# A change to a kernel

A Trainium2 kernel in raw Bass. Each change is traced through the code before it is run; then its result is given, and at the end why.

## The inputs

From the reference program:

~~~python
kernel_name = 'mk_recurrent_d2_jaxref_r8_ea5fa5'
~~~

The reference program's inputs, by name, type and shape:

~~~text
L0_attn_x: float32 [2, 512, 512]
L0_ffn_gate_w: float32 [512, 8]
L0_ffn_up_w: float32 [512, 1024]
L0_ffn_down_w: float32 [1024, 512]
L0_ffn_fc1_w: float32 [512, 256]
L0_ffn_fc2_w: float32 [256, 512]
L0_ffn_expert_w: float32 [256, 256]
L0_ffn_ln_gamma: float32 [512]
L0_ffn_ln_beta: float32 [512]
L1_attn_norm_w: float32 [512]
L1_attn_in_proj_w: float32 [18560, 512]
L1_attn_conv_w: float32 [10240, 4]
L1_attn_conv_b: float32 [10240]
L1_attn_dt_bias: float32 [128]
L1_attn_A_log: float32 [128]
L1_attn_Dp: float32 [128]
L1_attn_gnorm_w: float32 [8192]
L1_attn_out_proj_w: float32 [512, 8192]
L1_ffn_gate_q: int32 [1792, 512]
L1_ffn_gate_s: float32 [1792, 4]
L1_ffn_up_q: int32 [1792, 512]
L1_ffn_up_s: float32 [1792, 4]
L1_ffn_down_q: int32 [512, 1792]
L1_ffn_down_s: float32 [512, 14]
~~~

## The kernel

This version passes the check below. Parts that the changes do not touch are left out, as marked.

~~~python
from contextlib import ExitStack
import concourse.bass as bass
from concourse import mybir
F32 = mybir.dt.float32
U32 = mybir.dt.uint32
I32 = mybir.dt.int32
F32R = mybir.dt.float32r
ALU = mybir.AluOpType
ACT = mybir.ActivationFunctionType
P = 128
T = 1024
NT = T // P
D = 512
KD = D // P
NB = 2
SEQ = T // NB
TB = SEQ // P
TOPK = 6
EPS = 1e-5
UP = 1024
KU = UP // P
LAT = 256
KL = LAT // P
NE = 8
HEADS = 128
HP = 64
GROUPS = 8
NST = 128
HG = HEADS // GROUPS
CG = HG * HP
KC = CG // P
DI = HEADS * HP
CONV = 4
INT = 1792
KI = INT // P
GU = 2 * KD * P
TURN_STEP = 6
GROUP_N = 3 * NT * HG + 4 * HG
class Sems:
    def __init__(self, nc, ctx):
        self.nc, self.ctx = nc, ctx
    def __call__(self, name):
        return self.ctx.enter_context(self.nc.semaphore(name))
def chain_on(eng, sem):
    n = [0]
    def link(ins):
        n[0] += 1
        ins.then_inc(sem, 1)
        eng.wait_ge(sem, n[0])
    return link
def three_passes(nc, dst, l_hi, l_lo, r_hi, r_lo, start, stop):
    nc.tensor.matmul(dst, l_hi, r_hi, start=start, stop=False)
    nc.tensor.matmul(dst, l_hi, r_lo, start=False, stop=False)
    return nc.tensor.matmul(dst, l_lo, r_hi, start=False, stop=stop)
def layer0(nc, a, x1, x1_mv, ident, x1_dram, x1_stored, table):
    with ExitStack() as ctx:
        sem = Sems(nc, ctx)
        def sb(name, shape, dt=F32):
            return ctx.enter_context(nc.sbuf_tensor(name, shape, dt))
# ... lines 60 to 102 left out
        ps_a = ctx.enter_context(nc.psum_tensor("ps_a", [P, 4, 512], F32))
        ps_d = ctx.enter_context(nc.psum_tensor("ps_d", [P, 4, 512], F32))
# ... lines 105 to 135 left out
        A_N, D_N = 2 * KD + KU + 2 * KL, 3 * TB
        def a_dft(n, m): return NT + A_N * n + m
        def a_up(n, m): return NT + A_N * n + KD + m
        def a_lat(n, m): return NT + A_N * n + KD + KU + m
        def a_exo(n, m): return NT + A_N * n + KD + KU + KL + m
        def a_rout(n, t): return NT + A_N * n + KD + KU + 2 * KL + t
        def d_corr(n, t): return D_N * n + t
        def d_log(n, t): return D_N * n + TB + t
        def d_shared(n, t): return D_N * n + 2 * TB + t
# ... lines 145 to 173 left out
            def turn(eng_sem, i, base=4):
                if i >= base:
                    pe.wait_ge(eng_sem, i - base + 1)
# ... lines 177 to 253 left out
        def up_hi(act, k):
            nc.scalar.activation(upw_hi[:, k, :], upw[:, k, :], ACT.Copy).then_inc(up_hi_ready, 1)
# ... lines 256 to 319 left out
        def _(dve):
            link = chain_on(dve, dve_chain)
            def xn_rest(t):
                c = slice(t * P, (t + 1) * P)
                dve.wait_ge(act_took, t + 1)
                nc.vector.tensor_tensor(xnT_lo[:, :, c], ps_a[:, t % 4, :].rearrange("p (k c) -> p k c", k=KD),
                                        xnT_hi[:, :, c].bitcast(F32), ALU.subtract).then_inc(xn_lo_ready, 1)
            for t in range(NT):
                dve.wait_ge(x_loaded[t], 16)
                link(nc.vector.bn_stats(stats[:, t, :], x1[:, t, :]))
                link(nc.vector.bn_aggr(mv[:, t, :], stats[:, t, :]))
                nc.vector.tensor_scalar(mv[:, t, 1:2], mv[:, t, 1:2], EPS, None, ALU.add).then_inc(var_ready, 1)
            dve.wait_ge(std_ready, 1)
            link(nc.vector.reciprocal(rstd[:], std[:]))
# ... lines 334 to 430 left out
def layer1_inputs(nc, a, xn, mv, x1_stored, ident, ones, h_hi, h_lo, group_dram, acs_dram, g_dram):
    with ExitStack() as ctx:
        sem = Sems(nc, ctx)
        def sb(name, shape, dt=F32):
            return ctx.enter_context(nc.sbuf_tensor(name, shape, dt))
# ... lines 436 to 469 left out
        ps = ctx.enter_context(nc.psum_tensor("m_ps", [P, 8, 512], F32))
# ... lines 471 to 515 left out
        def g_store(sp, j):
            sp.wait_ge(g_ready, j + 1)
            sp.dma_start(g_dram[:, j, :], g[:, j % 4, :]).then_inc(g_stored[j % 4], 16)
        def pe_gate_up(pe, m):
            pe.wait_ge(gu_lo_ready, m + 1)
            for n in range(NB):
                if m:
                    pe.wait_ge(inner_ready[n], m)
                for part in range(2):
                    for k in range(KD):
                        at = slice((part * KD + k) * P, (part * KD + k + 1) * P)
                        c = slice(n * SEQ, (n + 1) * SEQ)
                        mm = three_passes(nc, ps[:, 2 * n + part, :], gu_hi[:, m % 2, at], gu_lo[:, m % 2, at],
                                          xn_hi[:, k, c], xn_lo[:, k, c], k == 0, k == KD - 1)
                mm.then_inc(gate_up_done[n], 1)
        def pe_down(pe, i):
# ... lines 532 to 543 left out
            mm.then_inc(down_done, 1)
        def pe_turn(src, first):
            for t in range(NT):
                mm = nc.tensor.transpose(ps[:, first + t // 4, (t % 4) * P:(t % 4 + 1) * P],
                                         src[:, t * P:(t + 1) * P], ident[:])
            mm.then_inc(turned, 1)
        def act_gate_up(act, m):
            act.wait_ge(gu_scaled, m + 1)
            if m >= 2:
                act.wait_ge(gate_up_done[NB - 1], m - 1)
            nc.scalar.activation(gu_hi[:, m % 2, :], gu_w[:, m % 2, :], ACT.Copy).then_inc(gu_hi_ready, 1)
        def act_down(act, i):
            act.wait_ge(d_scaled, i + 1)
            if i >= 2:
                act.wait_ge(down_done, i - 1)
            nc.scalar.activation(d_hi[:, i % 2, :], d_w[:, i % 3, :], ACT.Copy).then_inc(d_hi_ready, 1)
        def act_in(act, i):
            n = i // KI
            act.wait_ge(inner_ready[n], i % KI + 1)
            if i >= 2:
                act.wait_ge(down_done, i - 1)
            nc.scalar.activation(in_hi[:, i % 2, :], gated[:, 0, :] if n == 0 else inner1[:, i % KI, :],
                                 ACT.Copy).then_inc(in_hi_ready, 1)
        def act_out(act, j):
            act.wait_ge(down_done, KI * (j // TB + 1))
            if j >= 4:
                act.wait_ge(g_stored[j % 4], 16 * (j // 4))
            bank = j + 4 if j < TB else j - TB
            nc.scalar.activation(g[:, j % 4, :], ps[:, bank, :], ACT.Silu).then_inc(g_ready, 1)
        def act_exp(act, n):
            act.wait_ge(v_ready, n + 1)
            if n:
                act.wait_ge(acs_ready, n * TB)
            nc.scalar.activation(av, v[:, n, :], ACT.Abs).then_inc(act_chain, 1)
            act.wait_ge(act_chain, n + 1)
            nc.scalar.activation(e, av, ACT.Exp, scale=-1.0).then_inc(e_ready, 1)
        def act_decay(act, n):
            for t in range(n * TB, (n + 1) * TB):
                act.wait_ge(acs_ready, t + 1)
                last = acs[:, (t + 1) * P - 1:(t + 1) * P]
                ins = nc.scalar.activation(decay[:, t * P:(t + 1) * P], acs[:, t * P:(t + 1) * P], ACT.Exp,
                                           bias=last, scale=-1.0)
            ins.then_inc(decay_ready, 1)
            for i, t in enumerate((n * TB + 1, n * TB + 2)):
                ins = nc.scalar.activation(lastdecay[:, 2 * n + i:2 * n + i + 1],
                                           acs[:, (t + 1) * P - 1:(t + 1) * P], ACT.Exp)
            ins.then_inc(decay_ready, 1)
        def dve_log_terms(link, n):
            dve = nc.vector
            dve.wait_ge(e_ready, n + 1)
            dve.tensor_scalar(u1, e, 1.0, None, ALU.add).then_inc(u1_ready, 1)
            dve.wait_ge(u1_ready, n + 1)
            link(dve.tensor_scalar(av, u1, -1.0, None, ALU.add))
            link(dve.tensor_scalar(z, av, 0.0, None, ALU.is_equal))
            link(dve.tensor_tensor(av, av, z, ALU.add))
            link(dve.reciprocal(step, av))
            link(dve.tensor_tensor(step, step, e, ALU.mult))
            link(dve.tensor_tensor(z, z, e, ALU.mult))
# ... lines 602 to 615 left out
        def dve_decay(n):
            dve, c = nc.vector, slice(n * SEQ, (n + 1) * SEQ)
            dve.wait_ge(decay_ready, 2 * (n + 1))
            dve.tensor_tensor(decay[:, c], decay[:, c], dt[:, c], ALU.mult).then_inc(dd_ready, 1)
            for i in (2 * n, 2 * n + 1):
                dve.tensor_scalar(diag[:, i, :], ident[:], lastdecay[:, i:i + 1], None,
                                  ALU.mult).then_inc(diag_ready, 1)
        def dve_group():
            def banks(b):
                return ps[:, b:b + 2, :].rearrange("p b (t g h) -> p (b t) g h", t=4, g=GROUPS)
            def part(i):
                return group[:, :, i * NT * HG:(i + 1) * NT * HG].rearrange("p g (t h) -> p t g h", t=NT)
            dve = nc.vector
            for i, (at, bank) in enumerate(((0, 0), (2, 2), (1, 0))):
                dve.wait_ge(turned, i + 1)
                dve.tensor_copy(part(at), banks(bank)).then_inc(group_ready, 1)
            dve.wait_ge(turned, 4)
            dve.tensor_copy(group[:, :, 3 * NT * HG:].rearrange("p g (c h) -> p c g h", c=4),
                            ps[:, 2, :].rearrange("p (c g h) -> p c g h", c=4, g=GROUPS)).then_inc(group_ready, 1)
        def dve_in_lo(dve, i):
            dve.wait_ge(in_hi_ready, i + 1)
            nc.vector.tensor_tensor(in_lo[:, i % 2, :], gated[:, 0, :] if i < KI else inner1[:, i % KI, :],
                                    in_hi[:, i % 2, :].bitcast(F32), ALU.subtract).then_inc(in_lo_ready, 1)
        def dve_scale_gate_up(dve, m):
            dve.wait_ge(gu_loaded[m % 2], 32 * (m // 2 + 1))
            nc.vector.tensor_tensor(gu_w[:, m % 2, :], gu_q[:, m % 2, :], gu_w[:, m % 2, :],
                                    ALU.mult).then_inc(gu_scaled, 1)
        def dve_scale_down(dve, i):
            dve.wait_ge(d_loaded[i % 3], 32 * (i // 3 + 1))
            nc.vector.tensor_tensor(d_w[:, i % 3, :], d_q[:, i % 3, :], d_w[:, i % 3, :],
                                    ALU.mult).then_inc(d_scaled, 1)
# ... lines 647 to 669 left out
            def load_gate_up(m):
                if m >= 2:
                    sp.wait_ge(gu_lo_ready, m - 1)
                sp.dma_start(gu_q[:, m % 2, :], a["gu_q"][m]).then_inc(gu_loaded[m % 2], 16)
                sp.dma_start(gu_w[:, m % 2, :], a["gu_s"][m:m + 1, :].to_broadcast((P, GU))
                             ).then_inc(gu_loaded[m % 2], 16)
            def load_down(i):
                if i >= 3:
                    sp.wait_ge(d_lo_ready, i - 2)
                m = i % KI
                sp.dma_start(d_q[:, i % 3, :], a["d_q"][m]).then_inc(d_loaded[i % 3], 16)
                sp.dma_start(d_w[:, i % 3, :], a["d_s"][m:m + 1, :].to_broadcast((P, D))
                             ).then_inc(d_loaded[i % 3], 16)
# ... lines 683 to 810 left out
        def _(dve):
            link = chain_on(dve, dve_chain)
            nc.vector.tensor_scalar(var_eps[:], mv[:, :, 1], EPS, None, ALU.add).then_inc(var_ready, 1)
            dve.wait_ge(std_ready, 1)
            link(nc.vector.reciprocal(rstd[:], std[:]))
# ... lines 816 to 820 left out
            link(nc.vector.tensor_tensor(meansq[:], meansq[:], mv[:, :, 1], ALU.mult))
            nc.vector.tensor_scalar(meansq[:], meansq[:], EPS, None, ALU.add).then_inc(meansq_ready, 1)
            for t in range(2, NT):
                nc.vector.tensor_scalar(xn[:, t, :], xn[:, t, :], mv[:, t, 0:1], rstd[:, t:t + 1],
# ... lines 825 to 865 left out
            def rest_gate_up(m):
                pool.wait_ge(gu_hi_ready, m + 1)
                nc.gpsimd.tensor_tensor(gu_lo[:, m % 2, :], gu_w[:, m % 2, :], gu_hi[:, m % 2, :].bitcast(F32),
                                        ALU.subtract).then_inc(gu_lo_ready, 1)
            def rest_down(i):
                pool.wait_ge(d_hi_ready, i + 1)
                nc.gpsimd.tensor_tensor(d_lo[:, i % 2, :], d_w[:, i % 3, :], d_hi[:, i % 2, :].bitcast(F32),
                                        ALU.subtract).then_inc(d_lo_ready, 1)
# ... lines 874 to 889 left out
BC_SLOT = 2
LOADS = [("HG", k) for k in range(BC_SLOT)] + [("BC", 0)] + [("HG", k) for k in range(BC_SLOT, KC)]
NLOAD = len(LOADS)
CONVS = [2 + k for k in range(BC_SLOT)] + [1, 0] + [2 + k for k in range(BC_SLOT, KC)]
NCONV = len(CONVS)
C_AT, B_AT = CONVS.index(1), CONVS.index(0)
def slot_jobs(k):
    def ahead(i):
        return i // KC, i % KC
    before, after = ("Y", "X") if k < BC_SLOT else ("X", "Y")
# ... lines 900 to 908 left out
JOBS = [job for k in range(KC) for _, job in slot_jobs(k)]
ROLE = {job: role for k in range(KC) for role, job in slot_jobs(k)}
PER = {"ST": KC, "DIAG": KC, "OFF": KC, "H": NCONV, "T": KC, "G": KC, "CB": 1, "BT": 1}
BANKS = 4
def mixer(nc, a, acc, ident, ones, h_hi, h_lo, group_dram, acs_dram, x1_dram, g_dram, out):
    with ExitStack() as ctx:
        sem = Sems(nc, ctx)
        def sb(name, shape, dt=F32):
            return ctx.enter_context(nc.sbuf_tensor(name, shape, dt))
        mask = sb("s_mask", [P, P])
        par = sb("s_par", [P, 2, 66])
        steps = sb("s_steps", [P, 2, 3, TB, HG])
        cdecay = sb("s_cdecay", [P, 2, 2, HG])
        skip4 = sb("s_skip4", [P, 2, KC])
        w_raw = sb("s_w_raw", [P, 2, 2 * KD * P])
# ... lines 924 to 950 left out
        ps = ctx.enter_context(nc.psum_tensor("s_ps", [P, BANKS, 512], F32))
        ps_o = ctx.enter_context(nc.psum_tensor("s_ps_o", [P, TB, 512], F32))
# ... lines 953 to 990 left out
        class Unit:
            def __init__(self, g, b, first=False, last=False):
                self.g, self.b, self.u, self.first, self.last = g, b, 2 * g + b, first, last
                self.scans = not (isinstance(g, int) and g < 0)
            def ahead(self, n):
                if n == 1:
                    return Unit(self.g + self.b, 1 - self.b, first=not self.scans)
                return self if n == 0 else Unit(self.g - 1 + self.b, 1 - self.b)
            def at(self, per, i):
                return self.u * per + i + 1
        def exists(un, job):
            return not un.last if job[1] else un.scans
        def bank_free(pe, un, job):
            pos, owner = JOBS.index(job) - 1, un
            while True:
                if pos < 0:
                    if not owner.scans:
                        return
                    pos, owner = pos + len(JOBS), before(owner)
                if bank_of(owner, JOBS[pos]) == bank_of(un, job) and exists(owner, JOBS[pos]):
                    kind, ahead, i = JOBS[pos]
                    u = (un.u if owner is un else un.u - 1) + ahead
                    pe.wait_ge(freed[kind], u * PER[kind] + i + 1)
                    return
                pos -= 1
        def before(un):
            return Unit(-1, 1) if un.first else un.ahead(-1)
        freed = {**took, "DIAG": y_lo_ready, "H": tile_ready}
        def bank_of(un, job):
            return {"B": 0, "C": 1, "X": 2 + un.b, "Y": 3 - un.b}[ROLE[job]]
        def bank(un, job):
            return ps[:, bank_of(un, job), :]
        def load_slot(v, c):
            return (v.b + c) % 2, NLOAD * v.g + (NLOAD * v.b + c) // 2 + 1
        def loads_of(k):
            return [c for c in range(NLOAD) if LOADS[c] == ("HG", k) or k == BC_SLOT and LOADS[c][0] == "BC"]
        def loads_at_start(k):
            return loads_of(k) if k == 0 else [LOADS.index(("HG", k))] if k == BC_SLOT else []
        def loads_ahead(k):
            return [c for c in loads_of(k + 1) if c not in loads_at_start(k + 1)] if k + 1 < KC else []
        def conv_tile(v, i):
            j = CONVS[i]
            return bT[:, v.b, :] if j == 0 else cT[:, v.b, :] if j == 1 else hid[:, j - 2, :]
        def channel_tile_before(un, k):
            if not (un.scans if k == 0 else not un.last):
                return None
            i = CONVS.index(2 + (k - 1) % KC)
            return un.ahead(1 if k else 0), i, bank(un if k else before(un), ("H", 1, i))
        UNITS = NB * GROUPS
        x1_b = w_raw[:].rearrange("p b (h d) -> p (b h) d", d=D)
        g_b = w_lo[:].rearrange("p b (h d) -> p (b h) d", d=D).bitcast(F32)
        def ffn_b(t):
            return g_b[:, t % TB, :]
        def sp_back(sp, n):
            if n == 0:
                sp.wait_ge(w_lo_ready, UNITS * NLOAD)
            else:
                sp.wait_ge(out_ready, TB)
            sp.dma_start(x1_b, x1_dram[:, n * TB:(n + 1) * TB, :]).then_inc(back[n], 16)
            if n == 0:
                sp.wait_ge(tile_ready, UNITS * NCONV)
            sp.dma_start(g_b, g_dram[:, n * TB:(n + 1) * TB, :]).then_inc(back[n], 16)
        def product(eng, tensor_tensor, t):
            eng.wait_ge(op_took, (UNITS - NB + t // TB) * TB + t % TB + 1)
            eng.wait_ge(back[t // TB], 32)
            tensor_tensor(acc[:, t, :], acc[:, t, :], ffn_b(t), ALU.mult).then_inc(product_ready, 1)
        def dve_total(dve, t):
            dve.wait_ge(product_ready, t + 1)
            dve.wait_ge(back[t // TB], 32)
            nc.vector.tensor_tensor(acc[:, t, :], acc[:, t, :], x1_b[:, t % TB, :], ALU.add).then_inc(out_ready, 1)
        def sp_out(sp, tiles):
            for t in tiles:
                sp.wait_ge(out_ready, t + 1)
                sp.dma_start(out[:, t, :], acc[:, t, :]).then_inc(out_stored, 16)
        def sp_params(sp, v, wait):
            if wait is not None:
                sp.wait_ge(y_hi_ready, wait)
                sp.wait_ge(y_lo_ready, wait)
            sp.dma_start(par[:, v.b], a["par"][:, bass.ds(v.g, 1), :].rearrange("p g c -> p (g c)")
                         ).then_inc(par_loaded[v.b], 16)
            src = group_dram[:, bass.ds(v.g, 1), 0:3 * NT * HG].rearrange("p g (s t h) -> p (g s) (t h)", s=3, t=NT)
            sp.dma_start(steps[:, v.b].rearrange("p s t h -> p s (t h)"),
                         src[:, :, v.b * TB * HG:(v.b + 1) * TB * HG]).then_inc(par_loaded[v.b], 16)
            at = 3 * NT * HG + v.b * 2 * HG
            sp.dma_start(cdecay[:, v.b].rearrange("p c h -> p (c h)"),
                         group_dram[:, bass.ds(v.g, 1), at:at + 2 * HG].rearrange("p g c -> p (g c)")
                         ).then_inc(par_loaded[v.b], 16)
        def sp_load(sp, v, c, free=True):
            slot, _ = load_slot(v, c)
            if free:
                sp.wait_ge(w_lo_ready, v.u * NLOAD + c - 1)
            sp.dma_start(w_raw[:, slot, :], a["w_in"][bass.ds(v.g * NLOAD + c, 1), :, :].rearrange("o p n -> (o p) n")
                         ).then_inc(w_loaded[slot], 16)
        def sp_rows(sp, v, k, free=True):
            for h in (2 * k, 2 * k + 1):
                if free:
                    sp.wait_ge(diff_ready, v.u * HG + h - 3)
                    sp.wait_ge(scale_ready, v.u * HG + h - 3)
                sp.dma_start(rows[:, h % 4, :], acs_dram[bass.ds(v.g * HG + h, 1), v.b * SEQ:(v.b + 1) * SEQ]
                             .to_broadcast((P, SEQ))).then_inc(rows_loaded[h % 4], 16)
        def sp_unit(sp, un):
            v = un.ahead(1)
            if not un.scans:
                sp.dma_start(mask[:], a["mask"]).then_inc(mask_loaded, 16)
            for k in range(KC):
                if un.scans:
                    if not (un.first and k < 2):
                        sp.wait_ge(wo_lo_ready, un.u * KC + k - 1)
                    sp.dma_start(wo_raw[:, k % 2, :], a["w_out"][bass.ds(un.g * KC + k, 1), :, :]
                                 .rearrange("o p n -> (o p) n")).then_inc(wo_loaded[k % 2], 16)
                job = ("T", *divmod(k + 2, KC))
                if exists(un, job):
                    sp_rows(sp, un.ahead(job[1]), job[2], free=un.scans)
                if not un.last:
                    for c in loads_of(k):
                        sp_load(sp, v, c, free=un.scans or c >= 2)
                    if k == 0:
                        sp_params(sp, v, None if un.first or not un.scans else un.u * KC)
                elif k == 1:
                    sp_back(sp, 0)
        def sp_last(sp):
            sp_out(sp, range(TB))
            sp_back(sp, 1)
            sp_out(sp, range(TB, NT))
            sp.wait_ge(out_stored, 16 * NT)
        def pe_project(pe, v, c, half, dst, kind):
            slot, _ = load_slot(v, c)
            pe.wait_ge(w_hi_ready, v.at(NLOAD, c))
            pe.wait_ge(w_lo_ready, v.at(NLOAD, c))
            cols = slice(v.b * SEQ, (v.b + 1) * SEQ)
            for k in range(KD):
                at = slice((half * KD + k) * P, (half * KD + k + 1) * P)
                mm = three_passes(nc, dst, w_hi[:, slot, at], w_lo[:, slot, at], h_hi[:, k, cols], h_lo[:, k, cols],
                                  k == 0, k == KD - 1)
            mm.then_inc(done[kind], 1)
        def pe_cb(pe, v, dst):
            pe.wait_ge(tile_ready, v.at(NCONV, B_AT))
            for i in range(TB):
                c = slice(i * P, (i + 1) * P)
                mm = nc.tensor.matmul(dst[:, c], bT[:, v.b, c], cT[:, v.b, c], start=True, stop=True)
            mm.then_inc(done["CB"], 1)
        def pe_bt(pe, v, dst):
            for i in range(TB - 1):
                c = slice(i * P, (i + 1) * P)
                mm = nc.tensor.transpose(dst[:, c], bT[:, v.b, c], ident[:])
            mm.then_inc(done["BT"], 1)
        def pe_turn(pe, v, k, dst):
            pe.wait_ge(tile_ready, v.at(NCONV, CONVS.index(2 + k)))
            for i in range(TB):
                c = slice(i * P, (i + 1) * P)
                mm = nc.tensor.transpose(dst[:, c], hid[:, k, c], ident[:])
            mm.then_inc(done["T"], 1)
        def pe_state(pe, v, k, dst):
            pe.wait_ge(took["BT"], v.at(1, 0))
            pe.wait_ge(took["T"], v.at(KC, k))
            for i in range(TB - 1):
                mm = nc.tensor.matmul(dst[:, i * P:(i + 1) * P], b_l[:, v.b, i, :], hdd[:, k % 2, i, :],
                                      start=True, stop=True)
            mm.then_inc(done["ST"], 1)
        def pe_op(pe, v, k, tiles):
            if tiles[0] == 0:
                for s in (wo_hi_ready, wo_lo_ready, y_hi_ready, y_lo_ready):
                    pe.wait_ge(s, v.at(KC, k))
            for t in tiles:
                c = slice(t * P, (t + 1) * P)
                mm = three_passes(nc, ps_o[:, t, :], y_hi[:, k % 2, c], y_lo[:, k % 2, c], wo_hi[:, k % 2, :],
                                  wo_lo[:, k % 2, :], k == 0, k == KC - 1)
            if tiles[-1] == TB - 1:
                mm.then_inc(op_done, 1)
        def pe_ssq(pe, v, dst):
            pe.wait_ge(ssq_ready, v.at(KC - 1, KC - 2))
            for t in range(TB):
                mm = nc.tensor.matmul(dst[:, 3 * P + t:3 * P + t + 1], ssq[:, t * P:(t + 1) * P], ones[:, 0:1], start=True, stop=True)
            mm.then_inc(ssq_done, 1)
        def pe_diag(pe, v, k, dst):
            pe.wait_ge(m_ready, v.at(HG, 2 * k + 1))
            pe.wait_ge(took["T"], v.at(KC, k))
            for j in range(TB):
                c = slice(j * P, (j + 1) * P)
                for e in range(2):
                    mm = nc.tensor.matmul(dst[e * HP:(e + 1) * HP, c], hdt[:, k % 2, j, e * HP:(e + 1) * HP],
                                          lm[:, (2 * k + e) % 4, c], start=True, stop=True)
            mm.then_inc(done["DIAG"], 1)
        def pe_off(pe, v, k, dst):
            pe.wait_ge(took["ST"], v.at(KC, k))
            for j in range(TB - 1):
                mm = nc.tensor.matmul(dst[:, j * P:(j + 1) * P], state[:, k % 2, j, :],
                                      cT[:, v.b, (j + 1) * P:(j + 2) * P], start=True, stop=True)
            mm.then_inc(done["OFF"], 1)
        def pe_unit(pe, un):
            prev = before(un)
            for k in range(KC):
                done_pair = (un, k - 1) if k else (prev, KC - 1)
                for _, job in slot_jobs(k):
                    kind, n, i = job
                    if kind == "T" and done_pair[0].scans:
                        if done_pair[1] == 0 and not un.first:
                            pe.wait_ge(op_took, un.u * TB)
                        pe_op(pe, *done_pair, (0, 1))
                        pe_op(pe, *done_pair, (2, 3))
                    if not exists(un, job):
                        continue
                    v = un.ahead(n)
                    dst = bank(un, job)
                    bank_free(pe, un, job)
                    if kind == "CB":
                        pe_cb(pe, v, dst)
                    elif kind == "BT":
                        pe_bt(pe, v, dst)
                    elif kind == "ST":
                        if k == 0 and un.scans and not un.first:
                            pe_ssq(pe, prev, dst)
                        pe_state(pe, v, i, dst)
                    elif kind == "T":
                        pe_turn(pe, v, i, dst)
                    elif kind == "H":
                        j = CONVS[i]
                        c, half = (LOADS.index(("BC", 0)), j) if j < 2 else (LOADS.index(("HG", j - 2)), 0)
                        pe_project(pe, v, c, half, dst, "H")
                    elif kind == "G":
                        pe_project(pe, v, LOADS.index(("HG", i)), 1, dst, "G")
                    elif kind == "DIAG":
                        pe_diag(pe, v, k, dst)
                    else:
                        pe_off(pe, v, k, dst)
        def pe_last(pe):
            v = Unit(GROUPS - 1, 1)
            pe_op(pe, v, KC - 1, (0, 1))
            pe_op(pe, v, KC - 1, (2, 3))
            pe.wait_ge(took["OFF"], v.at(KC, KC - 1))
            pe_ssq(pe, v, bank(v, ("OFF", 0, KC - 1)))
        def act_w(act, v, c, first=False):
            slot, n = load_slot(v, c)
            act.wait_ge(w_loaded[slot], 16 * n)
            if not (first and c < 2):
                act_done(act, v, c - 2)
            nc.scalar.activation(w_hi[:, slot, :], w_raw[:, slot, :], ACT.Copy).then_inc(w_hi_ready, 1)
        def act_done(eng, v, c):
            u = v.u if c >= 0 else v.u - 1
            kind, k = LOADS[c % NLOAD]
            eng.wait_ge(done["H"], u * NCONV + (B_AT if kind == "BC" else CONVS.index(2 + k)) + 1)
        def act_diff(act, v, k, first=False):
            if not first:
                act.wait_ge(done["DIAG"], v.u * KC + k - 1)
            for h in (2 * k, 2 * k + 1):
                act.wait_ge(rows_loaded[h % 4], 16 * (v.u * (HG // 4) + h // 4 + 1))
                for i in range(TB):
                    c = slice(i * P, (i + 1) * P)
                    ins = nc.scalar.activation(lm[:, h % 4, c], rows[:, h % 4, c], ACT.Relu,
                                               bias=steps[:, v.b, 2, i, h:h + 1], scale=-1.0)
                ins.then_inc(diff_ready, 1)
        def act_exps(act, v, k):
            for h in (2 * k, 2 * k + 1):
                act.wait_ge(diff_ready, v.at(HG, h))
                nc.scalar.activation(lm[:, h % 4, :], lm[:, h % 4, :], ACT.Exp, scale=-1.0).then_inc(exp_ready, 1)
        def act_scale(act, v, k, first=False):
            if not first:
                act.wait_ge(took["OFF"], v.u * KC + k - 1)
            for h in (2 * k, 2 * k + 1):
                e = h % 2
                nc.scalar.activation(scale[e * HP:(e + 1) * HP, k % 2, :], rows[e * HP:(e + 1) * HP, h % 4, P:],
                                     ACT.Exp).then_inc(scale_ready, 1)
        def act_tap(act, v, i, src):
            j = CONVS[i]
            act.wait_ge(done["H"], v.at(NCONV, i))
            act.wait_ge(par_loaded[v.b], 48 * (v.g + 1))
            if not v.first or i >= 2:
                act.wait_ge(tile_ready, v.u * NCONV + i - 1)
            nc.scalar.activation(cv[:, i % 2, :], src, ACT.Identity,
                                 bias=par[:, v.b, 40 + j:41 + j],
                                 scale=par[:, v.b, 4 * j + 3:4 * j + 4]).then_inc(tap_ready, 1)
        def act_tanh(act, v, i, th):
            act.wait_ge(took["H"], v.at(NCONV, i))
            nc.scalar.activation(th, cv[:, i % 2, :], ACT.Tanh, scale=0.5).then_inc(th_ready, 1)
        def act_gate(act, v, k, src):
            act.wait_ge(done["G"], v.at(KC, k))
            if not v.first or k:
                act.wait_ge(took["G"], v.u * KC + k)
            nc.scalar.activation(tg[:], src, ACT.Tanh, scale=0.5).then_inc(tg_ready, 1)
        def act_y(act, un, k):
            act.wait_ge(y_ready, un.at(KC, k))
            if not (un.first and k < 2):
                act.wait_ge(op_done, un.u * KC + k - 1)
            nc.scalar.activation(y_hi[:, k % 2, :], bank(un, ("DIAG", 0, k)), ACT.Copy,
                                 scale=par[:, un.b, 58 + k:59 + k]).then_inc(y_hi_ready, 1)
        def act_sq(act, un, k):
            if k >= 2:
                act.wait_ge(ssq_ready, un.u * (KC - 1) + max(k - 2, 1))
            elif not un.first:
                act.wait_ge(ssq_ready, un.u * (KC - 1))
            nc.scalar.activation(sq[:, k % 2, :], bank(un, ("DIAG", 0, k)), ACT.Square).then_inc(sq_ready, 1)
        def act_wo(act, un, k):
            act.wait_ge(wo_loaded[k % 2], 16 * (un.u * (KC // 2) + k // 2 + 1))
            if not (un.first and k < 2):
                act.wait_ge(op_done, un.u * KC + k - 1)
            nc.scalar.activation(wo_hi[:, k % 2, :], wo_raw[:, k % 2, :], ACT.Copy).then_inc(wo_hi_ready, 1)
        def act_rms(act, v):
            act.wait_ge(ssq_took, v.at(1, 0))
            nc.scalar.activation(rms[:], meansq[:], ACT.Sqrt).then_inc(rms_ready, 1)
        def act_unit(act, un):
            v = un.ahead(1)
            for k in range(KC):
                tile = channel_tile_before(un, k)
                job = ("T", *divmod(k + 2, KC))
                two_on = (un.ahead(job[1]), job[2]) if exists(un, job) else None
                b_and_c = k == BC_SLOT and not un.last
                if tile:
                    act_tap(act, *tile)
                if not un.last:
                    for c in loads_at_start(k):
                        act_w(act, v, c, not un.scans)
                    if not b_and_c:
                        for c in loads_ahead(k):
                            act_w(act, v, c, not un.scans)
                if un.scans:
                    act_wo(act, un, k)
                if two_on:
                    act_diff(act, *two_on, not un.scans)
                    act_scale(act, *two_on, not un.scans)
                if tile:
                    act_tanh(act, *tile)
                if k == 0 and un.scans and not un.first:
                    act_rms(act, un.ahead(-1))
                if two_on:
                    act_exps(act, *two_on)
                if un.scans:
                    act_y(act, un, k)
                    act_sq(act, un, k)
                if b_and_c:
                    c_bank, b_bank = bank(un, ("H", 1, C_AT)), bank(un, ("H", 1, B_AT))
                    act_tap(act, v, C_AT, c_bank)
                    act_tap(act, v, B_AT, b_bank)
                    act_tanh(act, v, C_AT, c_bank)
                if not un.last:
                    act_gate(act, v, k, bank(un, ("G", 1, k)))
                if b_and_c:
                    act_tanh(act, v, B_AT, b_bank)
                    for c in loads_ahead(k):
                        act_w(act, v, c, not un.scans)
        def dve_state(dve, v, k, src, c):
            if c == 0:
                dve.wait_ge(done["ST"], v.at(KC, k))
                if k >= 2 or not v.first:
                    dve.wait_ge(done["OFF"], v.u * KC + k - 1)
                nc.vector.tensor_copy(state[:, k % 2, 0, :], src[:, 0:P]).then_inc(state_chain, 1)
                return
            dve.wait_ge(state_chain, (v.u * KC + k) * 2 + c)
            for e in range(2):
                h, cols = 2 * k + e, slice(e * HP, (e + 1) * HP)
                ins = nc.vector.scalar_tensor_tensor(
                    state[:, k % 2, c, cols], state[:, k % 2, c - 1, cols], cdecay[:, v.b, c - 1, h:h + 1],
                    src[:, c * P + e * HP:c * P + (e + 1) * HP], ALU.mult, ALU.add)
            ins.then_inc(state_chain if c == 1 else took["ST"], 1)
        def dve_turn(dve, v, k, src):
            dve.wait_ge(done["T"], v.at(KC, k))
            pair = slice(2 * k, 2 * k + 2)
            by_head = src.rearrange("p (c h e) -> p c h e", c=TB, h=2)
            nc.vector.tensor_tensor(hdd[:, k % 2].rearrange("p c (h e) -> p c h e", h=2), by_head[:, 0:TB - 1],
                                    steps[:, v.b, 1, 0:TB - 1, pair].unsqueeze(3).to_broadcast((P, TB - 1, 2, HP)),
                                    ALU.mult)
            nc.vector.tensor_tensor(hdt[:, k % 2].rearrange("p c (h e) -> p c h e", h=2), by_head,
                                    steps[:, v.b, 0, :, pair].unsqueeze(3).to_broadcast((P, TB, 2, HP)),
                                    ALU.mult).then_inc(took["T"], 1)
        def dve_conv(dve, v, i, src, d):
            j = CONVS[i]
            if d == 1:
                dve.wait_ge(tap_ready, v.at(NCONV, i))
            else:
                dve.wait_ge(conv_chain, (v.u * NCONV + i) * 2 + d - 1)
            dst = cv[:, i % 2, d:]
            nc.vector.scalar_tensor_tensor(dst, src[:, 0:SEQ - d], par[:, v.b, 4 * j + 3 - d:4 * j + 4 - d],
                                           dst, ALU.mult, ALU.add).then_inc(conv_chain if d < 3 else took["H"], 1)
        def dve_silu(dve, v, i, th):
            dve.wait_ge(th_ready, v.at(NCONV, i))
            nc.vector.scalar_tensor_tensor(conv_tile(v, i), th, 1.0, cv[:, i % 2, :], ALU.add,
                                           ALU.mult).then_inc(tile_ready, 1)
        def dve_gate(dve, v, k, src):
            dve.wait_ge(tg_ready, v.at(KC, k))
            nc.vector.scalar_tensor_tensor(gate[:, k, :], tg[:], 1.0, src, ALU.add, ALU.mult).then_inc(took["G"], 1)
        def dve_cb(dve, v, src):
            dve.wait_ge(done["CB"], v.at(1, 0))
            nc.vector.tensor_tensor(cbt[:, v.b], src.rearrange("p (c i) -> p c i", c=TB),
                                    mask[:].unsqueeze(1).to_broadcast((P, TB, P)), ALU.mult).then_inc(took["CB"], 1)
        def dve_bt(dve, v, src):
            dve.wait_ge(done["BT"], v.at(1, 0))
            nc.vector.tensor_copy(b_l[:, v.b].rearrange("p c n -> p (c n)"), src[:, 0:3 * P]).then_inc(took["BT"], 1)
        def dve_skip(dve, v):
            dve.wait_ge(par_loaded[v.b], 48 * (v.g + 1))
            nc.vector.tensor_scalar(skip4[:, v.b], par[:, v.b, 50:58], 4.0, None, ALU.mult).then_inc(skip_ready, 1)
        def dve_y_lo(dve, un, k):
            dve.wait_ge(sq_ready, un.at(KC, k))
            nc.vector.scalar_tensor_tensor(y_lo[:, k % 2, :], bank(un, ("DIAG", 0, k)), par[:, un.b, 58 + k:59 + k],
                                           y_hi[:, k % 2, :].bitcast(F32), ALU.mult,
                                           ALU.subtract).then_inc(y_lo_ready, 1)
        def dve_ssq(dve, v, src):
            dve.wait_ge(ssq_done, v.at(1, 0))
            nc.vector.tensor_scalar(meansq[:], src[:, 3 * P:3 * P + TB], 1.0 / CG, 256 * EPS, ALU.mult,
                                    ALU.add).then_inc(ssq_took, 1)
        def dve_out(dve, v):
            dve.wait_ge(rms_ready, v.at(1, 0))
            nc.vector.reciprocal(rrms[:], rms[:]).then_inc(rrms_ready, 1)
            dve.wait_ge(rrms_ready, v.at(1, 0))
            dve.wait_ge(op_done, v.at(KC, KC - 1))
            for t in range(TB):
                nc.vector.scalar_tensor_tensor(acc[:, v.b * TB + t, :], ps_o[:, t, :], rrms[:, t:t + 1],
                                               acc[:, v.b * TB + t, :], ALU.mult, ALU.add).then_inc(op_took, 1)
        def dve_yoff(dve, un, k):
            dve.wait_ge(done["OFF"], un.at(KC, k))
            dve.wait_ge(scale_ready, un.at(HG, 2 * k + 1))
            nc.vector.tensor_tensor(yoff[:], bank(un, ("OFF", 0, k))[:, 0:3 * P], scale[:, k % 2, :],
                                    ALU.mult).then_inc(took["OFF"], 1)
        def dve_y_skip(dve, un, k):
            y = bank(un, ("DIAG", 0, k))
            dve.wait_ge(done["DIAG"], un.at(KC, k))
            dve.wait_ge(skip_ready, un.at(1, 0))
            nc.vector.scalar_tensor_tensor(y, hid[:, k, :], skip4[:, un.b, k:k + 1], y, ALU.mult,
                                           ALU.add).then_inc(y_chain, 1)
        def dve_y_carried(dve, un, k):
            y = bank(un, ("DIAG", 0, k))[:, P:]
            dve.wait_ge(y_chain, (un.u * KC + k) * 2 + 1)
            dve.wait_ge(took["OFF"], un.at(KC, k))
            nc.vector.tensor_tensor(y, y, yoff[:], ALU.add).then_inc(y_chain, 1)
        def dve_y_gated(dve, un, k):
            y = bank(un, ("DIAG", 0, k))
            dve.wait_ge(y_chain, (un.u * KC + k) * 2 + 2)
            nc.vector.tensor_tensor(y, y, gate[:, k, :], ALU.mult).then_inc(y_ready, 1)
        def dve_unit(dve, un):
            v = un.ahead(1)
            if not un.scans:
                dve.wait_ge(mask_loaded, 16)
            for k in range(KC):
                st_job, turn_job = ("ST", *divmod(k + 1, KC)), ("T", *divmod(k + 2, KC))
                tile = channel_tile_before(un, k)
                st = (un.ahead(st_job[1]), st_job[2], bank(un, st_job)) if exists(un, st_job) else None
                if un.scans:
                    dve_yoff(dve, un, k)
                if tile:
                    dve_conv(dve, *tile, 1)
                    dve_conv(dve, *tile, 2)
                if st:
                    dve_state(dve, *st, 0)
                    if k == 0 and un.scans and not un.first:
                        dve_ssq(dve, un.ahead(-1), st[2])
                if un.scans:
                    dve_y_skip(dve, un, k)
                if st:
# ... lines 1437 to 1439 left out
                if st:
                    dve_state(dve, *st, 2)
                if k == 5 and not un.last:
                    dve_cb(dve, v, bank(un, ("CB", 1, 0)))
                if k == 6 and not un.last:
                    dve_bt(dve, v, bank(un, ("BT", 1, 0)))
                if un.scans:
                    dve_y_carried(dve, un, k)
                    dve_y_gated(dve, un, k)
                if tile:
                    dve_silu(dve, *tile)
                if exists(un, turn_job):
                    dve_turn(dve, un.ahead(turn_job[1]), turn_job[2], bank(un, turn_job))
                if k == 3 and not un.last:
                    dve_skip(dve, v)
                if k == 0 and un.scans and not un.first:
                    dve_out(dve, un.ahead(-1))
                if un.scans:
                    dve_y_lo(dve, un, k)
                if k == BC_SLOT and not un.last:
                    c_bank, b_bank = bank(un, ("H", 1, C_AT)), bank(un, ("H", 1, B_AT))
                    for d in (1, 2, 3):
# ... lines 1462 to 1467 left out
                    dve_silu(dve, v, B_AT, b_bank)
                elif not un.last:
                    dve_gate(dve, v, k, bank(un, ("G", 1, k)))
                if un.last and 3 <= k < 3 + TB:
                    dve_total(dve, k - 3)
        def dve_last(dve):
            v = Unit(GROUPS - 1, 1)
            dve_ssq(dve, v, bank(v, ("OFF", 0, KC - 1)))
            dve_out(dve, v)
            for t in range(TB, NT):
                product(dve, nc.vector.tensor_tensor, t)
            for t in range(TB, NT):
                dve_total(dve, t)
        def pool_w(pool, v, c):
            slot, _ = load_slot(v, c)
            pool.wait_ge(w_hi_ready, v.at(NLOAD, c))
            nc.gpsimd.tensor_tensor(w_lo[:, slot, :], w_raw[:, slot, :], w_hi[:, slot, :].bitcast(F32),
                                    ALU.subtract).then_inc(w_lo_ready, 1)
        def pool_sum(pool, un, k):
            pool.wait_ge(sq_ready, un.at(KC, k))
            if k > 1:
                pool.wait_ge(ssq_ready, un.u * (KC - 1) + k - 1)
            elif not un.first:
                pool.wait_ge(ssq_done, un.u)
            nc.gpsimd.tensor_tensor(ssq[:], sq[:, 0, :] if k == 1 else ssq[:], sq[:, k % 2, :],
                                    ALU.add).then_inc(ssq_ready, 1)
        def pool_m(pool, v, k):
            pool.wait_ge(took["CB"], v.at(1, 0))
            for h in (2 * k, 2 * k + 1):
                pool.wait_ge(exp_ready, v.at(HG, h))
                nc.gpsimd.tensor_tensor(lm[:, h % 4, :], lm[:, h % 4, :], cbt[:, v.b].rearrange("p c i -> p (c i)"),
                                        ALU.mult).then_inc(m_ready, 1)
        def pool_wo(pool, un, k):
            pool.wait_ge(wo_hi_ready, un.at(KC, k))
            nc.gpsimd.tensor_tensor(wo_lo[:, k % 2, :], wo_raw[:, k % 2, :], wo_hi[:, k % 2, :].bitcast(F32),
                                    ALU.subtract).then_inc(wo_lo_ready, 1)
        def pool_unit(pool, un):
            v = un.ahead(1)
            for k in range(KC):
                job = ("ST", *divmod(k + 1, KC))
                b_and_c = k == BC_SLOT and not un.last
                if exists(un, job):
                    pool_m(pool, un.ahead(job[1]), job[2])
                if not un.last:
                    for c in loads_at_start(k):
                        pool_w(pool, v, c)
                    if not b_and_c:
                        for c in loads_ahead(k):
                            pool_w(pool, v, c)
                if un.scans:
                    pool_wo(pool, un, k)
                    if k:
                        pool_sum(pool, un, k)
                if b_and_c:
                    for c in loads_ahead(k):
                        pool_w(pool, v, c)
                if un.last and 2 <= k < 2 + TB:
                    product(pool, nc.gpsimd.tensor_tensor, k - 2)
        def schedule(eng, unit, end):
            unit(eng, Unit(-1, 1))
            unit(eng, Unit(0, 0, first=True))
            with eng.Fori(0, GROUPS - 1) as g:
                unit(eng, Unit(g, 1))
                unit(eng, Unit(g + 1, 0))
            unit(eng, Unit(GROUPS - 1, 1, last=True))
            if end:
                end(eng)
        with nc.Block() as block:
            @block.sync
            def _(sp):
                schedule(sp, sp_unit, sp_last)
            @block.tensor
            def _(pe):
                schedule(pe, pe_unit, pe_last)
            @block.scalar
            def _(act):
                schedule(act, act_unit, lambda e: act_rms(e, Unit(GROUPS - 1, 1)))
            @block.vector
            def _(dve):
                schedule(dve, dve_unit, dve_last)
            @block.gpsimd
            def _(pool):
                schedule(pool, pool_unit, None)
def program(nc, a, out):
    with ExitStack() as ctx:
        def sb(name, shape, dt=F32):
            return ctx.enter_context(nc.sbuf_tensor(name, shape, dt))
        def dram(name, shape):
            return nc.dram_tensor(name, shape, F32, kind="Internal").ap()
# ... lines 1557 to 1572 left out
def shape_tables(np):
    t = np.arange(D)
    f = np.arange(D // 2)
    ang = 2 * np.pi * ((t[:, None] * f[None, :]) % D) / D
    cos, sin = np.cos(ang), np.sin(ang)
    sin[:, 0] = np.cos(np.pi * t)
# ... lines 1579 to 1581 left out
    tau = np.minimum(t, D - t)
    ci = np.cos(2 * np.pi * ((f[:, None] * tau[None, :]) % D) / D) * weight[:, None]
    si = ci.copy()
    si[0] = np.cos(np.pi * tau) / D
    idft = np.concatenate([ci, si], 0)
    def lay(m):
        return np.ascontiguousarray(m.reshape(KD, P, -1).transpose(1, 0, 2)).astype(np.float32)
    row = np.arange(T).reshape(NT, P).T[:, :, None] * (2 * D)
    return {"ident": np.eye(P, dtype=np.float32), "mask": np.triu(np.ones((P, P), np.float32)), "dft": lay(dft), "idft": lay(idft),
            "rowbase": np.broadcast_to(row, (P, NT, 8)).astype(np.uint32)}
def kernel(**inputs):
# ... lines 1593 to 1595 left out
    def c(v):
        return np.ascontiguousarray(v)
# ... lines 1598 to 1605 left out
    order = [t for g in range(GROUPS)
             for kind, k in LOADS
             for t in ((GROUPS * KC + g * KC + k, g * KC + k) if kind == "HG"
                       else (2 * GROUPS * KC + g, (2 * KC + 1) * GROUPS + g))]
    tiles = w_in[order].reshape(-1, 2, P, KD, P)
# ... lines 1611 to 1625 left out
    def steps(m):
        return m.reshape(KI, P, KD, P).transpose(0, 3, 2, 1)
# ... lines 1628 to 1634 left out
    a = {k: nc.dram_tensor(f"in_{k}", v.shape, mybir.dt.from_np(v.dtype), kind="ExternalInput").ap()
         for k, v in arrays.items()}
    out = nc.dram_tensor("out", (T, D), F32, kind="ExternalOutput").ap()
# ... lines 1638 to 1641 left out
~~~

## The check

Each version is built for the chip and then run in the instruction-level simulator with its race detector on. The run must end, and the outputs must be finite and agree with the reference within bounds. A version can fail by a data race, a semaphore race, a deadlock, NaN or inf, wrong values, a read of memory that it has not written, or a refusal by the build. The simulator fills memory that was never written with NaN and refuses most reads of bytes that still belong to an earlier tile.

## Change 1, to the kernel above

~~~diff
--- before.py
+++ after.py
@@ -1024,10 +1024,6 @@
             return (v.b + c) % 2, NLOAD * v.g + (NLOAD * v.b + c) // 2 + 1
         def loads_of(k):
             return [c for c in range(NLOAD) if LOADS[c] == ("HG", k) or k == BC_SLOT and LOADS[c][0] == "BC"]
-        def loads_at_start(k):
-            return loads_of(k) if k == 0 else [LOADS.index(("HG", k))] if k == BC_SLOT else []
-        def loads_ahead(k):
-            return [c for c in loads_of(k + 1) if c not in loads_at_start(k + 1)] if k + 1 < KC else []
         def conv_tile(v, i):
             j = CONVS[i]
             return bT[:, v.b, :] if j == 0 else cT[:, v.b, :] if j == 1 else hid[:, j - 2, :]
@@ -1093,21 +1089,21 @@
             if not un.scans:
                 sp.dma_start(mask[:], a["mask"]).then_inc(mask_loaded, 16)
             for k in range(KC):
+                if not un.last:
+                    for c in loads_of(k):
+                        sp_load(sp, v, c, free=un.scans or c >= 2)
+                    if k == (2 if un.scans else 0):
+                        sp_params(sp, v, None if un.first or not un.scans else un.u * KC)
+                elif k == 1:
+                    sp_back(sp, 0)
+                job = ("T", *divmod(k + 2, KC))
+                if exists(un, job):
+                    sp_rows(sp, un.ahead(job[1]), job[2], free=un.scans)
                 if un.scans:
                     if not (un.first and k < 2):
                         sp.wait_ge(wo_lo_ready, un.u * KC + k - 1)
                     sp.dma_start(wo_raw[:, k % 2, :], a["w_out"][bass.ds(un.g * KC + k, 1), :, :]
                                  .rearrange("o p n -> (o p) n")).then_inc(wo_loaded[k % 2], 16)
-                job = ("T", *divmod(k + 2, KC))
-                if exists(un, job):
-                    sp_rows(sp, un.ahead(job[1]), job[2], free=un.scans)
-                if not un.last:
-                    for c in loads_of(k):
-                        sp_load(sp, v, c, free=un.scans or c >= 2)
-                    if k == 0:
-                        sp_params(sp, v, None if un.first or not un.scans else un.u * KC)
-                elif k == 1:
-                    sp_back(sp, 0)
         def sp_last(sp):
             sp_out(sp, range(TB))
             sp_back(sp, 1)
@@ -1297,11 +1293,8 @@
                 if tile:
                     act_tap(act, *tile)
                 if not un.last:
-                    for c in loads_at_start(k):
+                    for c in loads_of(k):
                         act_w(act, v, c, not un.scans)
-                    if not b_and_c:
-                        for c in loads_ahead(k):
-                            act_w(act, v, c, not un.scans)
                 if un.scans:
                     act_wo(act, un, k)
                 if two_on:
@@ -1325,8 +1318,6 @@
                     act_gate(act, v, k, bank(un, ("G", 1, k)))
                 if b_and_c:
                     act_tanh(act, v, B_AT, b_bank)
-                    for c in loads_ahead(k):
-                        act_w(act, v, c, not un.scans)
         def dve_state(dve, v, k, src, c):
             if c == 0:
                 dve.wait_ge(done["ST"], v.at(KC, k))
@@ -1505,22 +1496,15 @@
             v = un.ahead(1)
             for k in range(KC):
                 job = ("ST", *divmod(k + 1, KC))
-                b_and_c = k == BC_SLOT and not un.last
+                if not un.last:
+                    for c in loads_of(k):
+                        pool_w(pool, v, c)
                 if exists(un, job):
                     pool_m(pool, un.ahead(job[1]), job[2])
-                if not un.last:
-                    for c in loads_at_start(k):
-                        pool_w(pool, v, c)
-                    if not b_and_c:
-                        for c in loads_ahead(k):
-                            pool_w(pool, v, c)
                 if un.scans:
                     pool_wo(pool, un, k)
                     if k:
                         pool_sum(pool, un, k)
-                if b_and_c:
-                    for c in loads_ahead(k):
-                        pool_w(pool, v, c)
                 if un.last and 2 <= k < 2 + TB:
                     product(pool, nc.gpsimd.tensor_tensor, k - 2)
         def schedule(eng, unit, end):
~~~

### Trace

1. Hunks in the diff's order.
- Helpers: `loads_at_start` and `loads_ahead` are removed; `loads_of` stays.
- `sp_unit`: within a slot k the order was wo_raw, rows, w_raw loads, params. It becomes w_raw loads, params, rows, wo_raw. In scanning units `sp_params` moves from k == 0 to k == 2. Buffers: w_raw, par, steps, cdecay, rows, wo_raw, and w_raw and w_lo through the moved `sp_back`. Semaphores: w_loaded, par_loaded, rows_loaded, wo_loaded, and back in `sp_back`.
- `act_unit`, first hunk: `act_w` runs for `loads_of(k)` in slot k, after the `act_tap` of the tile. Touches w_hi and w_hi_ready.
- `act_unit`, second hunk: the `act_w` calls at the end of slot 2 are removed.
- `pool_unit`: `pool_w` runs for `loads_of(k)` before `pool_m`. The late calls at slot 2 go. Touches w_lo and w_lo_ready.

2. Helper values. `LOADS` is HG0, HG1, BC0, HG2 ... HG7, so NLOAD = 9. `loads_of` gives 0:[0], 1:[1], 2:[2,3], 3:[4], ..., 7:[8]. Before, ACT did c=0,1 in slot 0, c=2 in slot 1, c=3 at the start of slot 2, c=4 at its end, then one load per slot up to c=8 in slot 6. Now each load is converted in its own slot. All nine are still converted once each, in ascending order, on ACT and on Pool. Do the removed helpers have a remaining caller? In the printed lines only the removed calls used them, so no name dangles there.

3. Can a later `act_w` overwrite w_hi while PE still reads it? `act_done(act, v, c - 2)` is kept for every c but the first two of the prologue. For c=3 it waits on `done["H"]` for HG1: u*NCONV + 2. For c=4 it waits on the BC load: u*NCONV + 4. Whether G precedes H within a slot lies in `slot_jobs`, partly left out. Every conversion happens at the same point or later in ACT's program than before, with the same wait, so this edge is not weakened.

4. Can w_raw be overwritten early by the moved SP load? `sp_load` waits `w_lo_ready, v.u * NLOAD + c - 1`. For c=3 that is base + 2, meaning `pool_w` of c=0 and c=1 has completed. The Pool subtraction reads w_raw after `w_hi_ready`, so ACT's read is covered too. Slot parity (v.b + c) % 2 makes c=3 reuse c=1's slot. No overwrite race arises.

5. Prologue, un = Unit(-1, 1), v = Unit(0, 0). `un.scans` is false, so params are issued at k == 0: `if k == (2 if un.scans else 0)`. Slot 0: load 0 without a wait, then three params DMAs, par_loaded[0] = 48. Slot 1: load 1 without a wait. Slot 2: load 2 waits w_lo_ready >= 1, load 3 waits >= 2. ACT slot 0 converts c=0. ACT slot 1 has a tile: `CONVS.index(2 + 0)` = 0, so `act_tap(v, 0)` waits par_loaded[0] >= 48, which is met once the params land. Then c=1 is converted, Pool makes w_lo_ready 2, and SP proceeds. The same pattern carries to c=8, giving w_hi_ready = w_lo_ready = 9. The printed edges let the prologue run.

6. First scanning unit, un = Unit(0, 0, first=True), v = un.ahead(1) = Unit(0, 1), so v.u = 1, v.b = 1, v.g = 0. Where are v's params issued? In SP slot 2, after both loads of that slot. SP slot 2 in program order:
- load c=2 waits w_lo_ready >= 1*9 + 2 - 1 = 10;
- load c=3 waits w_lo_ready >= 1*9 + 3 - 1 = 11;
- only then `sp_params(sp, v, None ...)`, which raises par_loaded[1] to 48.
`free=un.scans or c >= 2` is true, so both waits are live.

7. Who brings w_lo_ready to 11? Pool's `pool_w(pool, v, 1)` in slot 1, which first waits `w_hi_ready, v.at(NLOAD, c)` = 9 + 1 + 1 = 11. Who brings w_hi_ready to 11? ACT's `act_w(act, v, 1)` in slot 1. In the old code this call sat in ACT slot 0 through `loads_ahead(0)` = [1]. Now it sits behind the slot 1 tile:
`if tile: act_tap(act, *tile)` and then `for c in loads_of(k): act_w(...)`.

8. Does slot 1 of this unit have a tile? `channel_tile_before(un, 1)`: k is not 0 and un.last is false, so it returns v = un.ahead(1), i = 0. `act_tap` waits `par_loaded[v.b], 48 * (v.g + 1)`: par_loaded[1] >= 48. The prologue raised index 0 only, and `sp_params` is called only in `sp_unit`. The increments for index 1 are exactly those that SP has yet to issue in slot 2.

9. Closing the ring: ACT slot 1 waits for params of Unit(0, 1). SP issues them after load 3. Load 3 waits w_lo_ready >= 11. Pool's eleventh w_lo waits w_hi_ready >= 11. ACT's eleventh w_hi follows the blocked tap in ACT's own program. ACT's wait precedes that instruction on its in-order stream, so no timing breaks the ring. In slot 0 ACT converts only c=0, leaving both counts at 10 at most. Could the moved params have been safe in the old order? There, c=1 was converted in slot 0 and params were issued in slot 0, so neither half of the ring existed.

10. Remaining places. `sp_rows` in slot 1 waits for diff_ready and scale_ready of the heads four earlier, produced in an earlier ACT slot, and load 1, now ahead of it in this unit, waits only for the previous unit's w_lo, so its move adds no ring here. `pool_w` ahead of `pool_m` waits only on ACT's `act_w` of the same slot, which sits before `act_exps` there. `pool_m` of slot k needs exps made in ACT slot k-1. Par overwrite is guarded by `wait` on y_hi_ready and y_lo_ready, and a later issue only helps. No new operand or allocation appears, so space and engine legality are unchanged.

11. Weighing. No race shows up in the printed prologue, and the ring of step 9 is reached in the first scanning unit on every schedule, before any output is written. The forecast is that the run stops with SP, ACT and Pool waiting on each other, and PE and DVE behind them.

Verdict before the run: it deadlocks (chance of passing: 3 in 100).

### Result

The version deadlocked.

~~~text
DeadlockException: Deadlock detected!
simulate(): machine quiescent with 8 timeline(s) still parked — deadlock:
  Core 0: ACT waits for SP, SP waits for PL, PL waits for ACT.
  The program has branches, so an instruction said to be still to come may never run.
  Core 0: ACT is stuck at I-7862 (EventSemaphore, just before kernel.py:1255): s_par_loaded1 (Sem199) is 0 and must be >= 48. SP I-4036 (DMACopy, kernel.py:1065) would add 16, but comes 1 instruction after I-4035, where SP is stuck; 5 more instructions would add to it.
  Core 0: SP is stuck at I-4035 (DMACopy, kernel.py:1078): s_w_lo_ready (Sem228) is 10 and must be >= 11. PL I-10994 (TensorTensor, kernel.py:1475) would add 1, but PL is stuck at it; 25 more instructions would add to it.
  Core 0: PL is stuck at I-10994 (TensorTensor, kernel.py:1475): s_w_hi_ready (Sem227) is 10 and must be >= 11. ACT I-7866 (Activation, kernel.py:1223) would add 1, but comes 3 instructions after I-7862, where ACT is stuck; 25 more instructions would add to it.
  Core 0: PE is stuck at I-5271 (EventSemaphore, just before kernel.py:1137): s_st_took (Sem216) is 2 and must be >= 3. DVE I-9446 (TensorScalarPtr, kernel.py:1331) would add 1, but comes 10 instructions after I-9430, where DVE is stuck; 29 more instructions would add to it.
  Core 0: DVE is stuck at I-9430 (TensorScalarPtr, kernel.py:1352): s_tap_ready (Sem232) is 10 and must be >= 11. ACT I-7863 (Activation, kernel.py:1255) would add 1, but comes 1 instruction after I-7862, where A
~~~

## Trying a fix

Step 9 found this ring. ACT lacks `s_par_loaded1` (0 of 48), SP stands at load 3 lacking `s_w_lo_ready` (10 of 11), and Pool lacks `s_w_hi_ready` (10 of 11). The parameters must precede load 3; issuing them in slot 1 does that and keeps them deferred past slot 0.

~~~diff
--- before.py
+++ after.py
@@ -1093,5 +1093,5 @@
                     for c in loads_of(k):
                         sp_load(sp, v, c, free=un.scans or c >= 2)
-                    if k == (2 if un.scans else 0):
+                    if k == (1 if un.scans else 0):
                         sp_params(sp, v, None if un.first or not un.scans else un.u * KC)
                 elif k == 1:
~~~

In slot 1, load 1 waits only for `v.u * NLOAD`, all from the previous unit, so the parameters reach the slot 1 tap. Their y waits count only earlier units, and the target's last readers are as before. The left-out `slot_jobs` and the reordered loads could still hide a second ring, but each printed wait looks to an earlier slot, or to work ahead of the waiter. A pass is likely. Chance of passing: 88 in 100.

The patched version passed the check.

The run confirms that the patched version passes in the simulator, not on a chip; the slot orders in the left-out `slot_jobs` are confirmed only through that pass. The patch cures the fault and gives up one slot of the deferral. "The parameters must precede load 3" is too strong: running `act_w` of c=1 ahead of slot 1's `act_tap` would also break the printed ring, though no run tested it.

## Why change 1 failed

The rule comes from the code: each stream runs its waits in program order, so a producer must not sit behind a wait that needs its consumer. In the passing kernel, SP issued the parameters in slot 0 and ACT converted c=1 in slot 0, so neither link existed.

A chip would hang too: the Trainium skill's page on debugging hangs lists an unsatisfiable set of semaphore waits as a cause. Not run.

The trace in hindsight. The forecast was right. Steps 6 to 9 decided it, and they hold. Step 11's remark that PE and DVE stand behind the ring is confirmed by their entries in the message. Step 3 left the order of G and H to `slot_jobs`, partly left out, and did not rest the verdict on it. The pass of the patched version bears out, in the simulator, what steps 3, 4 and 10 say of the moved conversions, loads and rows.

To carry over. When a DMA is moved later on a queue that also waits to reuse buffers, list the waits now ahead of it and follow each to its producer, and on through the waits of that producer. Check that no producer on the way sits, on its own engine, behind a wait for that same DMA, especially where the change also delays the producer by a slot.
